# A change to a kernel

A Trainium2 kernel in raw Bass. Each change is traced through the code before it is run; then its result is given, and at the end why.

## The inputs

From the reference program:

~~~python
kernel_name = 'mk_metaformer_d1_conv_nhwc128_2ec4f1'
~~~

The reference program's inputs, by name, type and shape:

~~~text
x: float32 [4, 32, 128, 128]
L0_conv_key_w: float32 [1, 16, 16, 9, 2]
L0_conv_key_skip_w: float32 [1, 16]
L0_conv_key_skip_b: float32 [16]
L0_conv_query_w: float32 [1, 16, 16, 9, 2]
L0_conv_query_skip_w: float32 [1, 16]
L0_conv_query_skip_b: float32 [16]
L0_conv_value_w: float32 [1, 16, 16, 9, 2]
L0_conv_value_skip_w: float32 [1, 16]
L0_conv_value_skip_b: float32 [16]
L0_conv_proj_w: float32 [16, 1, 32, 17, 2]
L0_conv_proj_skip_w: float32 [16, 1]
L0_conv_proj_skip_b: float32 [1]
L0_conv_norm1_g: float32 [1]
L0_conv_norm1_b: float32 [1]
L0_conv_attn_norm_g: float32 [1]
L0_conv_attn_norm_b: float32 [1]
L0_conv_norm2_g: float32 [1]
L0_conv_norm2_b: float32 [1]
L0_conv_mixer_w1: float32 [1, 1, 32, 17, 2]
L0_conv_mixer_skip_w1: float32 [1, 1]
L0_conv_mixer_skip_b1: float32 [1]
L0_conv_mixer_norm_g1: float32 [1]
L0_conv_mixer_norm_b1: float32 [1]
L0_conv_mixer_w2: float32 [1, 1, 32, 17, 2]
L0_conv_mixer_skip_w2: float32 [1, 1]
L0_conv_mixer_skip_b2: float32 [1]
L0_conv_mixer_norm_g2: float32 [1]
L0_conv_mixer_norm_b2: float32 [1]
L0_conv_mixer_out_g: float32 [1]
L0_conv_mixer_out_b: float32 [1]
L0_ffn_W: float32 [128, 128]
L0_ffn_V: float32 [128, 128]
L0_ffn_gamma: float32 [128]
L0_ffn_beta: float32 [128]
~~~

## The kernel

This version passes the check below. Parts that the changes do not touch are left out, as marked.

~~~python
from contextlib import ExitStack
import numpy as np
import concourse.bass as bass
from concourse import mybir
F32 = mybir.dt.float32
I32 = mybir.dt.int32
ALU = mybir.AluOpType
ACT = mybir.ActivationFunctionType
AX = mybir.AxisListType
NT, H, W = 128, 128, 128
NB, TB = 4, 32
NH, HG = 16, 4
MH, MW = 32, 16
MODES = MW * 2 * MH
LH, LW = 16, 8
NF = 65
PIX = H * W
LN_C_EPS, EPS = 1e-6, 1e-5
XC = 8
XR = H // XC
LN_POOL = [8, 8, 12, 12, 12, 12, 12, 8]
G4 = NT // 4
P2_T = 12
P2_MOVE = 128
P1_T = 4
P1_N = NT // P1_T
P1_AT = [4 * c + k for c in range(XC) for k in (*range(LN_POOL[c] // 4, 4), *range(LN_POOL[c] // 4))]
LN_POOL_N = [sum(LN_POOL[:c]) // 4 for c in range(XC + 1)]
LN_ACT_N = [4 * c - LN_POOL_N[c] for c in range(XC + 1)]
LAG_P2, LAG_M2 = 5, 7
MIX_RING = 5
XN_OUT = 4 * ["xn_0_3"] + 2 * ["xn_4_5"] + 2 * ["xn_6_7"]
MIX_ACT = 4
XA_AFTER = {3: (0,), 11: (1,), 15: (2,), 23: (3,), 27: (4,), 31: (5, 6, 7)}
LAG_TR, LAG_MV, LAG_W, LAG_WX, LAG_SQ = 6, 7, 8, 9, 10
STEPS, BURN = 16, 8
G0_EARLY, WARM = 11, 4
BM_ACT, LEAD, WARM_2 = 2, 6, 3
ROOTS_1 = XC + 6
Z3_OF = {1: (0, 4), 2: (0, 2, 4)}
GUESS = 0.5
Q = H // STEPS
CHUNKS = TB * Q
GR = NB
TOL = 1e-5
FUNCS = [("c", 0), ("c", 32)] + [("c", k) for k in range(1, 32)] + [("s", k) for k in range(1, 33)]
ROWS = ([("c", k) for k in range(33)] + [("s", k) for k in range(1, 33)]
        + [("c", k) for k in range(33, 65)] + [("s", k) for k in range(33, 64)])
SCALARS = ["norm1_g", "attn_norm_g", "attn_norm_b", "norm2_g", "norm2_b", "mixer_norm_g1",
           "mixer_norm_b1", "mixer_norm_g2", "mixer_out_g", "mixer_out_b", "mixer_skip_w1",
           "mixer_skip_b1", "mixer_skip_w2"]
ROW_AT = {n: (i, 1) for i, n in enumerate(SCALARS)}
for _i, _n in enumerate(["query_skip_w", "key_skip_w", "value_skip_w", "proj_skip_w"]):
    ROW_AT[_n] = (len(SCALARS) + NH * _i, NH)
ROW_W = len(SCALARS) + 4 * NH
ROW_AT["mixer_w1"] = (ROW_W, MH * 17 * 2)
ROW_AT["mixer_w2"] = (ROW_W + MH * 17 * 2, MH * 17 * 2)
ROW_N = ROW_W + 2 * MH * 17 * 2
def constants():
    n = np.arange(128)
    def func(f, k):
        a = 2 * np.pi * n * k / 128
        return np.cos(a) if f == "c" else np.sin(a)
    half = np.array([2 ** -0.5 if f == "c" and k in (0, 32) else 1 for f, k in FUNCS])
    basis = np.stack([func(f, k) * (2 ** -0.5 if f == "c" and k in (0, 64) else 1) for f, k in ROWS], 1) / 128
    gram = np.stack([func(f, k) for f, k in FUNCS[:64]], 1) / 128 * half[:64] * 16
# ... lines 67 to 100 left out
CONST, CONST_AT = constants()
def metaformer(nc, t, out):
# ... lines 103 to 106 left out
    with ctx:
        def sb(name, shape, dt=F32):
            return ctx.enter_context(nc.sbuf_tensor(name, shape, dt))
        def sem(name):
            return ctx.enter_context(nc.semaphore(name))
        PS = ctx.enter_context(nc.psum_tensor("PS", [128, 8, 512], F32))
        CST = sb("CST", [128, CONST.shape[1]])
        def const(name):
            a, n = CONST_AT[name]
            return CST[:, a:a + n]
# ... lines 117 to 119 left out
        def const_on(name, n):
            a = CONST_AT[name][0]
            return CST[:, a:a + n]
# ... lines 123 to 126 left out
        BIG3 = sb("BIG3", [128, PIX])
        SML = sb("SML", [128, 2624])
        FLAG = sb("FLAG", [1, 1], I32)
        def flat(a):
            n = 1
            for k in a.shape:
                n *= k
            names = "abcde"[:len(a.shape)]
            v = a.rearrange(" ".join(names) + " -> (" + " ".join(names) + ")") if len(names) > 1 else a
            return v.unsqueeze(0)
# ... lines 137 to 142 left out
        a0 = BIG2[:, :].rearrange("h (t w) -> h t w", w=W)
# ... lines 144 to 162 left out
        edge_t = SML[0:64, 512:640]
        gx = SML[:, 640:768]
        fold = BIG3[:, 11972:12004]
        modes0_fn = BIG3[0:64, 12004:12036]
        row_var = SML[:, 1600:1728]
        pswv = BIG3[:, 12304:12320]
        PRM = BIG3[:, 12544:12544 + ROW_N]
        gf = BIG3[:, 12416:12544]
        t0 = BIG3[:, 14800:15824]
        prob_t = BIG3[:, 15824:16336].rearrange("p (g t) -> p g t", g=4)
        scr = BIG3[:, 0:512].rearrange("t (n s) -> t n s", s=TB)
        prob = BIG3[:, 512:1024].rearrange("t (n s) -> t n s", s=TB)
        stmp = BIG3[:, 1024:1536].rearrange("t (n s) -> t n s", s=TB)
        g_s = BIG3[:, 1536:1664]
        cbd = BIG3[:, 1664:1792]
        cf = BIG3[:, 1792:1920]
        k1x = BIG3[:, 1920:2048]
        c32 = BIG3[:, 2048:2080]
        g_c = BIG3[:, 2080:2112]
        smax = BIG3[:, 2112:2128]
        ssum = BIG3[:, 2128:2144]
        cx = BIG3[:, 14800:15824]
        sq_dump = BIG3[:, 0:1024]
        xrep = BIG3[:, 4192:10336].rearrange("p (b w k h) -> p b w k h", b=4, k=3, h=MH)
        PROD_AT = [(BIG2, 6144 + 1536 * k) for k in range(6)] + [(BIG3, 10336), (BIG3, 2144)]
        def prod(n):
            tile, a = PROD_AT[n % 8]
            return tile[:, a:a + 1536].rearrange("p (w k h) -> p w k h", k=3, h=MH)
        x_mix = BIG3[:, 5632:5632 + 512 * MIX_RING].rearrange("t (k w h) -> t k w h", k=MIX_RING, h=H)
        zt = BIG3[0:64, 0:4096].rearrange("k (t p) -> k t p", p=32)
        ta1 = BIG3[:, 4096:8192].rearrange("k (g n) -> k g n", n=H)
        y_m = BIG3[:, 8192:9216]
        ma = BIG3[:, 9216:10240]
        zw = BIG3[:, 10240:11264]
# ... lines 197 to 206 left out
        def w_bank(g):
            return 2 + g % 2 if g < G4 - 4 else 8 - G4 + g
        def scale_of(g):
            return row_scale[:, g // 4, :, 4 * (g % 4):4 * (g % 4) + 4]
        wx_step = BIG3[:, :].rearrange("d (b q j t) -> d b q j t", b=NB, q=Q, t=TB)
        def wx(g):
            v = BIG3[:, :].rearrange("d (b h t) -> d b h t", b=NB, t=TB)
            return v[:, 4 * g // TB, :, 4 * g % TB:4 * g % TB + 4]
# ... lines 215 to 218 left out
        cft = SML[:, 1024:1152]
        acft = SML[:, 1152:1280]
# ... lines 221 to 236 left out
        def s(name):
            if name not in scn:
                scn[name] = len(scn)
                assert len(scn) <= 54
            return sc[:, scn[name]:scn[name] + 1]
        def prm(name):
            a, n = ROW_AT[name]
            return PRM[:, a:a + n]
        def modes(a):
            return a.rearrange("t (w v h) -> t w v h", v=2, h=MH)
        z3_1 = BIG3[:, 4096:5632].rearrange("t (w k h) -> t w k h", k=3, h=MH)
        z3_2 = BIG3[:, 9216:10752].rearrange("t (w k h) -> t w k h", k=3, h=MH)
        wy_rows = nc.dram_tensor("wy_rows", [NH, 3 * MW * MH], F32).ap()
        rs_rows = nc.dram_tensor("rs_rows", [XC, H, XR], F32).ap()
        xn_tok = nc.dram_tensor("xn_rows", [NT, H, W], F32).ap()
        xn_row = xn_tok.rearrange("t h w -> h t w")
        sems = {}
        def S(name):
            if name not in sems:
                sems[name] = sem(name)
            return sems[name]
        def bank(k):
            return PS[:, k, :]
        cx_ps = PS[:, 0:2, :].rearrange("t a n -> t (a n)")
        y_ps = PS[:, 2:4, :].rearrange("t a n -> t (a n)")
# ... lines 262 to 264 left out
        def four(x, n):
            u, j = n // 2, n % 2
            return x[:, 8 * u:8 * u + 8, :].rearrange("h (a j t) w -> h a j (t w)", a=2, j=2)[:, :, j, :]
        def four_at(n):
            t = 8 * (n // 2) + 2 * (n % 2)
            return [t, t + 1, t + 4, t + 5]
        def columns(g):
            return x_t[:, :, 4 * g:4 * g + 4].rearrange("t h w -> t w h")
        def halves(k):
            return bank(k).rearrange("h (a x) -> h a x", a=2)
        def emptied(e, name, n):
            if (n + 1) // 2:
                e.wait_ge(S(name + "_act"), (n + 1) // 2)
            if n // 2:
                e.wait_ge(S(name + "_dve"), n // 2)
        def empty(e, name, n0, n1, move):
            act = e is scalar_engine
            for n in range(n0, n1):
                if (n % 2 == 0) == act:
                    e.wait_ge(S(name + "_filled"), n + 1)
                    move(e, n).then_inc(S(name + ("_act" if act else "_dve")), 1)
        def copy(e, o, i):
            return e.activation(o, i, ACT.Copy) if e is scalar_engine else e.tensor_copy(o, i)
        def move_rs(e, n):
            b, t = P1_T * P1_AT[n] // TB, P1_T * P1_AT[n] % TB
            return copy(e, rs[:, b, :, t:t + P1_T], PS[:, n % 4, :].rearrange("w (t f) -> w f t", t=P1_T))
        def mode_parts():
            v = PS[:, 4:6, :].rearrange("t a (k s v w) -> t s w v (a k)", k=8, s=2, v=2)
            yield slice(0, 16), v[:, 0]
            yield slice(31, 16, -1), v[:, 1, :, :, 1:16]
            yield slice(16, 17), v[:, 1, :, :, 0:1]
        def move_rx(e, n):
            return copy(e, rx[:, 4 * n:4 * n + 4, :].rearrange("f j t -> f (j t)"), bank(n % 4))
        def move_zt(base):
            return lambda e, n: copy(e, zt[:, :, 4 * n:4 * n + 4],
                                     PS[0:64, base + n % 4, :].rearrange("k (p t) -> k t p", p=4))
        def move_ta(ta, base):
            return lambda e, n: copy(e, ta[:, 4 * n:4 * n + 4, :].rearrange("k g n -> k (g n)"),
                                     bank(base + n % 4))
        def move_p2(e, n):
            k = P2_N[n]
            return copy(e, p2[:, :, P2_T * n:P2_T * n + k],
                        PS[:, 6 + n % 2, 0:33 * k].rearrange("w (t f) -> w f t", f=33))
        def move_lnw(e, n):
            return copy(e, ln_w[:, n % 2].rearrange("w (h t) -> w h t", t=4),
                        bank(n % 2).rearrange("w (t h) -> w h t", t=4))
        def at(states, g, j):
            return states[:, :, bass.ds(j, 1), TB * g:TB * g + TB]
        def start_kept(g):
            a, b = TB * g, TB * g + TB
            last = y_s[:, :, STEPS - 1, a:b]
            yield start_a[:, 1:Q, a:b], last[:, 0:Q - 1, :]
            yield start_a[:, 0, a + 1:b], last[:, Q - 1, 0:TB - 1]
        def sums(g, dj):
            return PS[:, g + GR * dj, 0:Q * TB].rearrange("d (q j t) -> d q j t", q=Q, t=TB)
        def unrolled(n, turn):
            for i in range(1, n):
                turn(i)
        def recur(e, sweep, results=None, judge=None):
            def looped(n, turn):
                with e.Fori(1, n) as i:
                    turn(i)
# ... lines 327 to 350 left out
        def _(sp):
# ... lines 352 to 367 left out
            for n in range(NH):
                sp.dma_start(wr[TB * (n % HG):TB * (n % HG) + TB, n // HG].rearrange("s w k h -> s (w k h)"),
                             wy_rows[n:n + 1, :].to_broadcast([TB, 3 * MW * MH])).then_inc(S("rep_w"), 16)
            sp.wait_ge(S("ts"), 3)
            for b in range(NB):
                for n in range(HG):
                    sp.dma_start(xrep[TB * n:TB * n + TB, b].rearrange("s w k h -> s (w k h)"),
                                 ts[TB * b:TB * b + TB].rearrange("t w k h -> t (w k h)")).then_inc(S("rep_x_01" if b < 2 else "rep_x_23"), 16)
            for name in ("mixer_w1", "mixer_w2"):
                a, n = ROW_AT[name]
                sp.dma_start(PRM[:, a:a + n], flat(t[name]).to_broadcast([128, n])).then_inc(S("mixer_in"), 16)
            sp.wait_ge(S("xn_0_3"), 64)
            sp.wait_ge(S("xn_4_5"), 32)
# ... lines 381 to 383 left out
            for c in range(XC):
                if c % 2 == 0:
                    sp.wait_ge(S("gram"), c // 2 + 1)
                rows = slice(XR * c, XR * c + XR)
                sp.dma_start(x_t[:, rows, :], xn_tok[:, rows, :]).then_inc(S("xt_in"), 16)
            for c in range(XC):
                sp.wait_ge(S("ln2_coef"), c + 1)
                sp.dma_start(rs_rows[c], ln_r[:, XR * c:XR * c + XR]).then_inc(S("rs_out"), 16)
                sp.wait_ge(S("rs_out"), 16 * (c + 1))
                sp.dma_start(row_scale[:, c].rearrange("d h t -> d (h t)"),
                             flat(rs_rows[c]).to_broadcast([128, H * XR])).then_inc(S("rs_in"), 16)
            def results(turn):
                for g in range(G4):
                    sp.wait_ge(S("result"), turn * G4 + g + 1)
                    sp.dma_start(out_row[:, 4 * g:4 * g + 4, :],
                                 a0[:, 4 * g:4 * g + 4, :]).then_inc(S("stored"), 16)
            results(0)
            sp.wait_ge(S("judged"), 1)
# ... lines 402 to 407 left out
        def _(pool):
            seq = [0]
            def link(ins):
                seq[0] += 1
                ins.then_inc(S("pool_seq"), 1)
                pool.wait_ge(S("pool_seq"), seq[0])
# ... lines 414 to 416 left out
            last.then_inc(S("qk_c"), 1)
            for c in range(XC):
                pool.wait_ge(S("ln_coef"), c + 1)
                for n in range(XR * c, XR * c + LN_POOL[c]):
                    last = pool.tensor_scalar(x_h[:, n, :], x_h[:, n, :], ln_r[:, n:n + 1],
                                              ln_b[:, n:n + 1], ALU.mult, ALU.add)
                    if n % P1_T == P1_T - 1:
                        last.then_inc(S("ln_pool"), 1)
            pool.memset(gf, 0.0).then_inc(S("gf_zero"), 1)
            pool.wait_ge(S("prod"), 2 * NH)
            pool.wait_ge(S("xt_in"), 16 * XC)
            for g in range(32):
                if g % MIX_ACT != MIX_ACT - 1:
                    if g >= MIX_RING:
                        pool.wait_ge(S("mix_filled"), g + 1 - MIX_RING)
                    pool.tensor_copy(x_mix[:, g % MIX_RING], columns(g)).then_inc(S("x_mix_pool"), 1)
            pool.wait_ge(S("kap"), 1)
            pool.wait_ge(S("a0"), 32)
            pool.wait_ge(S("mix_filled"), 32)
            for g in range(G4):
                v = slice(4 * g, 4 * g + 4)
                pool.tensor_tensor(m1[:, v, :], a0[:, v, :], kap[:, v].unsqueeze(2).to_broadcast([128, 4, W]),
                                   ALU.mult).then_inc(S("ka0"), 1)
                for c in XA_AFTER.get(g, ()):
                    pool.wait_ge(S("ka0"), 4 * c + 4)
                    v = slice(XR * c, XR * c + XR)
                    pool.dma_start(a0[:, v, :], x_row[:, v, :], accum_op=ALU.add).then_inc(S("xa"), 16)
            pool.wait_ge(S("xa"), 16 * XC)
            pool.wait_ge(S("bet"), 1)
            for i in range(G4 + 1):
# ... lines 447 to 453 left out
                if i:
                    v = slice(4 * i - 4, 4 * i)
                    pool.wait_ge(S("bm1"), i)
                    pool.wait_ge(S("bm1_act"), i)
                    pool.tensor_tensor(a0[:, v, :], a0[:, v, :], m1[:, v, :], ALU.add).then_inc(S("xm"), 1)
            pool.wait_ge(S("g0"), 1)
            pool.wait_ge(S("root_of"), ROOTS_1 + XC)
            for g in range(G4):
                pool.wait_ge(S("lnw_filled"), g + 1)
# ... lines 463 to 472 left out
        def _(pe):
            def mm(o, l, rhs, start=True, stop=True, **k):
                return pe.matmul(o, l, rhs, start=start, stop=stop, **k)
            def tr(o, i):
                n = i.partition_size() if callable(i.partition_size) else i.partition_size
                return pe.matmul(o, i, ident[0:n, 0:n], is_transpose=True, start=True, stop=True)
            def gram(b, q0, q1):
                for q in range(q0, q1):
                    v = rs[:, b, 4 * q:4 * q + 4, :].rearrange("w f t -> w (f t)")
                    last = mm(PS[:, 7, 128 * b:128 * b + 128], v, v, q == 0, q == 31)
                if q1 == 32:
                    last.then_inc(S("gram"), 1)
            pe.wait_ge(S("basis_in"), 16)
            pe.wait_ge(S("ffn_in"), 16 * 4)
# ... lines 487 to 529 left out
            def low_gram(j0, j1):
                for j in range(j0, j1):
                    f = rx[0:64 if j == 0 else 128, j, :]
                    mm(PS[:, 0, 0:128], f, f, j == 0, False)
# ... lines 534 to 552 left out
            def attend(hg, ks=(0, 1)):
                for k in ks:
                    pe.wait_ge(S("prod"), 2 * HG * hg + HG * (k + 1))
                    for a in range(2):
                        for b in range(NB):
                            tb = slice(TB * b, TB * b + TB)
                            v = prod(4 * hg + b)[:, 8 * k:8 * k + 8]
                            rhs = v[:, :, 0::2, :] if a else v[:, :, 1:2, :].to_broadcast([128, 8, 2, MH])
                            last = mm(PS[tb, 2 + k, :], prob_t[:, hg, tb], rhs, hg == 0 and a == 0,
                                      hg == 3 and a == 1, skip_group_check=True)
                return last
            gram(1, 12, 32)
            gram(2, 0, 14)
            pe.wait_ge(S("prob"), 1)
            for k in range(4):
                last = tr(PS[:, 4, 128 * k:128 * k + 128], prob[:, 4 * k:4 * k + 4, :])
            last.then_inc(S("pt_filled"), 1)
            gram(2, 14, 26)
            pe.wait_ge(S("prob_t"), 1)
            attend(0).then_inc(S("prod_used"), 1)
            pe.wait_ge(S("cbd"), 1)
            tr(PS[:, 6, 0:128], cbd).then_inc(S("c_filled"), 1)
            gram(2, 26, 32)
            gram(3, 0, 6)
            attend(1).then_inc(S("prod_used"), 1)
            pe.wait_ge(S("cft"), 1)
            tr(PS[:, 6, 128:256], cft).then_inc(S("cf_filled"), 1)
            for k in range(2):
                last = mm(bank(k), cft, t0[:, 512 * k:512 * k + 512])
            last.then_inc(S("cx_filled"), 1)
            gram(3, 6, 20)
            attend(2).then_inc(S("prod_used"), 1)
            gram(3, 20, 32)
            attend(3, [0])
            pe.wait_ge(S("gx"), 1)
            pe.wait_ge(S("cf"), 1)
            for b in range(NB):
                tb = slice(TB * b, TB * b + TB)
                last = mm(PS[tb, 6, 0:32], fold, gx[:, tb])
            last.then_inc(S("gf_filled"), 1)
            attend(3, [1])
            mm(PS[0:1, 7, 0:1], ones[0:1, 0:1], ones[0:1, 0:1]).then_inc(S("y_filled"), 1)
            pe.wait_ge(S("gf"), 1)
            mm(PS[:, 6, 256:384], cft, gf).then_inc(S("k1_filled"), 1)
            pe.wait_ge(S("dg"), 1)
            mm(PS[:, 6, 384:512], ones, dg).then_inc(S("bc_filled"), 1)
            def transposes(i, z3, n, zb):
                if n in Z3_OF[i]:
                    pe.wait_ge(S(f"z3_{i}"), Z3_OF[i].index(n) + 1)
                for p in range(4 * n, 4 * n + 4):
                    part, w = p // 16, p % 16
                    last = tr(PS[0:64, zb + n % 4, 128 * (p % 4):128 * (p % 4) + 128], z3[:, w, 1 - part:3 - part, :])
                last.then_inc(S(f"zt{i}_filled"), 1)
            def rows(i, ta, tb, n0=0, n1=8):
                for n in range(n0, n1):
                    if n >= 4:
                        emptied(pe, f"ta{i}", n - 3)
                    for g in range(4 * n, 4 * n + 4):
                        last = mm(PS[:, tb + n % 4, 128 * (g % 4):128 * (g % 4) + 128],
                                  zt[:, 4 * g:4 * g + 4, :], fr[0:64, :])
                    last.then_inc(S(f"ta{i}_filled"), 1)
            pe.wait_ge(S("acft"), 1)
            for g in range(32):
                if g >= 4:
                    pe.wait_ge(S("a0"), g - 3)
                if g % MIX_ACT == MIX_ACT - 1:
                    pe.wait_ge(S("x_mix_act"), (g + 1) // MIX_ACT)
                else:
                    pe.wait_ge(S("x_mix_pool"), g + 1 - (g + 1) // MIX_ACT)
                for w in range(4):
                    last = mm(PS[:, 4 + g % 4, 128 * w:128 * w + 128], x_mix[:, g % MIX_RING, w, :], acft)
                last.then_inc(S("mix_filled"), 1)
                if g == 3:
                    pe.wait_ge(S("kap_dg"), 1)
                    mm(PS[:, 3, 0:128], ones, dg).then_inc(S("kap_filled"), 1)
                if g >= 24:
                    n = g - 24
                    if n == 0:
                        pe.wait_ge(S("kap"), 1)
                    if n >= 4:
                        pe.wait_ge(S("zt1"), n - 3)
                    transposes(1, z3_1, n, 0)
            pe.wait_ge(S("zt1"), 8)
            rows(1, ta1, 0)
            emptied(pe, "ta1", 8)
            pe.wait_ge(S("a0"), 32)
            def pair(u, ta, banks, filled):
                for a in range(2):
                    for j in range(2):
                        rows = slice(64 * j, 64 * j + 64)
                        last = mm(PS[:, banks[j], 256 * a:256 * a + 256], ta[rows, 2 * u + a, :],
                                  block_w[rows, 256 * j:256 * j + 256])
                        if a:
                            last.then_inc(S(filled), 1)
            for turn in range(0, G4 + LAG_P2, 4):
# ... lines 648 to 676 left out
            def skip_factors(n):
                if n == 4:
                    pe.wait_ge(S("dg2"), 1)
                    mm(PS[:, 3, 128:256], ones, dg)
                    pe.wait_ge(S("z0"), 1)
                    tr(PS[0:64, 3, 256:384], z0).then_inc(S("z0t_filled"), 1)
                if n == 7:
                    pe.wait_ge(S("z0t"), 1)
                    mm(PS[:, 3, 384:512], fr[0:64, :], z0t).then_inc(S("g0_filled"), 1)
# ... lines 686 to 729 left out
            def from_last(g):
                a, b = TB * g, TB * g + TB
                last = y_s[:, :, STEPS - 1, a:b]
                mm(PS[:, g, 0:1], v_t, s("zero"))
                mm(PS[:, g, 1:TB], v_t, last[:, Q - 1, 0:TB - 1])
                return mm(PS[:, g, TB:Q * TB], v_t, last[:, 0:Q - 1, :])
            def sweep(k0, j0, turns):
                for dj in range(0 if j0 == 0 else 1, 2):
                    for g in range(GR):
                        pe.wait_ge(S("state"), GR * (k0 + dj - 1) + g + 1)
                        (mm(sums(g, dj), v_t, at(y_s, g, j0)) if dj else from_last(g)).then_inc(S("vy"), 1)
                def turn(i):
                    for dj in range(2):
                        for g in range(GR):
                            pe.wait_ge(S("state"), i * (2 * GR) + (GR * (k0 + dj) + g + 1 - GR))
                            mm(sums(g, dj), v_t, at(y_s, g, i * 2 + (j0 + dj - 1))).then_inc(S("vy"), 1)
                turns((STEPS - j0) // 2, turn)
            def results(turn):
                for g in range(G4):
                    if turn or g >= 8:
                        pe.wait_ge(S("result"), turn * G4 + g - 7)
                    if turn == 0 and g < 2 * GR:
                        pe.wait_ge(S("state"), GR * (BURN + STEPS - 1) + max(1, g + 1 - GR))
                    for j in range(4):
                        last = tr(PS[:, g % 8, 128 * j:128 * j + 128],
                                  y_s[:, :, :, 4 * g + j].rearrange("d q j -> d (q j)"))
                    last.then_inc(S("yt_filled"), 1)
            def judge(p):
                pe.wait_ge(S("gap"), 1)
                tr(PS[0:1, 0, 0:128], s("gap")).then_inc(S("gap_filled"), 1)
            recur(pe, sweep, results, judge)
        @block.scalar
        def _(act):
            def load_table(function):
                act.activation(sc[0:1, 59:60], ident[0:1, 0:1], function)
            roots = [0]
            def root(o, i, eps=None):
                roots[0] += 1
                act.wait_ge(S("root_of"), roots[0])
                if eps is None:
                    act.activation(o, i, ACT.Sqrt).then_inc(S("root"), 1)
                else:
                    act.activation(o, i, ACT.Sqrt, bias=s(eps)).then_inc(S("root"), 1)
            def spectra(c):
                for n in range(4 * c, 4 * c + 4):
                    act.wait_ge(S("rs_filled"), n + 1)
                    move_rs(act, n).then_inc(S("rs"), 1)
# ... lines 777 to 785 left out
            act.dma_start(v_t, t["V"]).then_inc(S("ffn_in"), 16)
            act.dma_start(s("gamma"), t["gamma"].unsqueeze(1)).then_inc(S("ffn_in"), 16)
            act.dma_start(s("beta"), t["beta"].unsqueeze(1)).then_inc(S("ffn_in"), 16)
            for name, (a, n) in ROW_AT.items():
                if n <= NH:
                    act.dma_start(PRM[:, a:a + n], flat(t[name]).to_broadcast([128, n])).then_inc(S("prm"), 16)
            root(ln_r[:, 0:XR], row_var[:, 0:XR], "eps_c")
            for c in range(XC):
# ... lines 794 to 801 left out
                if c == 0:
                    act.wait_ge(S("wt_filled"), 1)
                    act.activation(aqk.rearrange("m k n -> m (k n)"), PS[:, 4, 0:64], ACT.Copy)
                    act.activation(w_t, PS[:, 5, 0:128], ACT.Copy)
                    act.activation(v_t, PS[:, 5, 128:256], ACT.Copy).then_inc(S("wt"), 1)
                if c:
                    spectra(c - 1)
# ... lines 809 to 830 left out
            act.wait_ge(S("pt_filled"), 1)
            act.activation(prob_t.rearrange("p g t -> p (g t)"), bank(4), ACT.Copy).then_inc(S("prob_t"), 1)
            load_table(ACT.Sqrt)
            act.wait_ge(S("cx_filled"), 1)
            act.activation(cx, cx_ps, ACT.Copy).then_inc(S("cx"), 1)
            act.wait_ge(S("cx"), 1)
            act.activation(sq_dump, cx, ACT.Square, accum_out=s("p_cx")).then_inc(S("p_cx"), 1)
            act.wait_ge(S("gram"), 4)
            for i in range(4):
                q = slice(TB * i, TB * i + TB)
                last = act.activation(gx[q, :].rearrange("p (b t) -> p b t", b=NB),
                                      PS[q, 7, :].rearrange("p (b i t) -> p b i t", b=NB, i=4)[:, :, i, :],
                                      ACT.Copy, scale=256.0)
            last.then_inc(S("gx"), 1)
            act.wait_ge(S("gf_filled"), 1)
            act.wait_ge(S("gf_zero"), 1)
            for b in range(NB):
                tb = slice(TB * b, TB * b + TB)
                last = act.activation(gf[tb, tb], PS[tb, 6, 0:32], ACT.Copy)
            last.then_inc(S("gf"), 1)
            act.wait_ge(S("ma"), 1)
            act.activation(ztmp, ma, ACT.Square, accum_out=s("p_ma")).then_inc(S("p_ma"), 1)
            def mix_columns(g):
                act.activation(x_mix[:, g % MIX_RING], columns(g), ACT.Copy).then_inc(S("x_mix_act"), 1)
            act.wait_ge(S("xt_in"), 16 * XC)
            mix_columns(MIX_ACT - 1)
            root(s("al"), s("rt"))
            root(s("rm"), s("rt"))
            for g in range(32):
                if g == 6:
                    act.wait_ge(S("zw"), 1)
                    act.activation(ztmp, zw, ACT.Square, accum_out=s("p_z1")).then_inc(S("p_z1"), 1)
                if g == 14:
                    root(s("r1"), s("rt"))
                act.wait_ge(S("mix_filled"), g + 1)
                act.activation(a0[:, :, 4 * g:4 * g + 4],
                               PS[:, 4 + g % 4, :].rearrange("h (w t) -> h t w", w=4), ACT.Copy).then_inc(S("a0"), 1)
                if g % MIX_ACT == MIX_ACT - 1 and g + MIX_ACT < 32:
                    mix_columns(g + MIX_ACT)
            load_table(ACT.Gelu)
            empty(act, "ta1", 0, 8, move_ta(ta1, 0))
            for i in range(G4 + LAG_M2):
                if i < G4:
                    act.wait_ge(S("u_sum"), i + 1)
                    v = four(m1, i)
                    act.activation(v, v, ACT.Gelu, bias=s("cu")).then_inc(S("m1"), 1)
# ... lines 877 to 888 left out
            def bm1_act(g):
                for n in range(4 * g, 4 * g + BM_ACT):
                    last = act.activation(m1[:, n, :], m1[:, n, :], ACT.Copy, scale=bet[:, n:n + 1])
                last.then_inc(S("bm1_act"), 1)
# ... lines 893 to 931 left out
                def turn(i):
                    for dj in range(2):
                        if dj and j0 == 0 and type(i) is int and 2 * i + dj == STEPS - 1:
                            act.wait_ge(S("start_kept"), 2 * GR)
                        for g in range(GR):
                            act.wait_ge(S("vy_wx"), i * (2 * GR) + (GR * (k0 + dj - 1) + g + 1))
                            act.activation(at(y_s, g, i * 2 + (j0 + dj)), sums(g, dj),
                                           ACT.Sigmoid, bias=s("bb")).then_inc(S("state"), 1)
# ... lines 940 to 942 left out
        def _(dve):
            seq = [0]
            def link(ins):
                seq[0] += 1
                ins.then_inc(S("dve_seq"), 1)
                dve.wait_ge(S("dve_seq"), seq[0])
            TT, TS, STT = dve.tensor_tensor, dve.tensor_scalar, dve.scalar_tensor_tensor
            roots = [0]
            def ask_root(i, eps):
                TS(s("rt"), i, eps, None, ALU.add).then_inc(S("root_of"), 1)
            def inv_root(o, i, eps, times=None):
                ask_root(i, eps)
                take_root(o, times)
            def take_root(o, times=None):
                roots[0] += 1
                dve.wait_ge(S("root"), roots[0])
                link(dve.reciprocal(o, o))
                if times is not None:
                    link(TT(o, o, times, ALU.mult))
            def ln_rows(c, src, rows):
                for row in rows:
                    last = dve.bn_stats(ln_st[:, c % 2, row, :], src[:, XR * c + row, :])
                return last
            def ln_moments(c, src, rows, keep):
                st = ln_st[:, c % 2]
                link(ln_rows(c, src, rows))
                d, dd, v = ln_tmp[:, 4, :], ln_tmp[:, 5, :], ln_tmp[:, 6, :]
                TT(ln_tmp[:, 2 + c % 2:7:4 - c % 2, :].rearrange("p k v -> p v k"), st[:, :, 1:3], st[:, :, 4:6], ALU.add)
                link(TT(d, st[:, :, 1], st[:, :, 4], ALU.subtract))
                link(STT(dd, d, 0.25, d, ALU.mult, ALU.mult))
                keep = keep[:, XR * c:XR * c + XR] if keep is not None else ln_tmp[:, c % 2, :]
                STT(keep, v, 1.0 / W, dd, ALU.mult, ALU.add).then_inc(S("root_of"), 1)
            def ln_coefs(c, done):
                roots[0] += 1
                dve.wait_ge(S("root"), roots[0])
                rs, b = ln_r[:, XR * c:XR * c + XR], ln_b[:, XR * c:XR * c + XR]
                link(dve.reciprocal(rs, rs))
                STT(b, ln_tmp[:, 2 + c % 2, :], -0.5, rs, ALU.mult, ALU.mult).then_inc(S(done), 1)
                dve.wait_ge(S(done), c + 1)
# ... lines 982 to 997 left out
            def lows(v):
                return v.rearrange("n w (q h) -> n w q h", h=8)[:, :, 0::3, :]
            def val(part):
                return w_val[:, :, 1:9, part].rearrange("n (k h) w -> n w k h", k=2)
            def proj(part):
                return lows(w_proj[:, :, 1:1 + LW, part].rearrange("n h w -> n w h"))
# ... lines 1004 to 1025 left out
            dve.wait_ge(S("wt"), 1)
            dve.wait_ge(S("prm"), 16 * (len(ROW_AT) - 2))
            wq, wk = prm("query_skip_w"), prm("key_skip_w")
            TT(wqk, wq, wk, ALU.mult)
# ... lines 1030 to 1040 left out
            link(TS(s("v0"), PS[:, 6, 0:1], 1.0 / H, None, ALU.mult))
            dve.wait_ge(S("prm"), 16 * (len(ROW_AT) - 2))
            inv_root(s("s1"), s("v0"), EPS, prm("norm1_g"))
            dve.tensor_copy(s("x0"), s("s1")).then_inc(S("s1"), 1)
            dve.wait_ge(S("xn_4_5"), 32)
            empty(dve, "rx", 0, 8, move_rx)
# ... lines 1047 to 1066 left out
            dve.wait_ge(S("wy3"), 2)
            TS(g_s, PS[:, 0, 0:NT], s("s1"), None, ALU.mult).then_inc(S("g_s"), 1)
            dve.wait_ge(S("g_t_filled"), 1)
            dve.memset(cbd, 0.0)
# ... lines 1071 to 1079 left out
            link(dve.tensor_reduce(smax, scr, AX.X, ALU.max))
            TT(scr, scr, smax.unsqueeze(2).to_broadcast([128, NH, TB]), ALU.subtract).then_inc(S("s_shift"), 1)
            def products(hg, k0=0, b0=0, b1=None):
                if hg >= 2:
                    dve.wait_ge(S("prod_used"), hg - 1)
                for k in range(k0, 2):
                    w = slice(8 * k, 8 * k + 8)
                    for b in range(b0 if k == k0 else 0, NB if k or b1 is None else b1):
                        TT(prod(4 * hg + b)[:, w], xrep[:, b, w], wr[:, hg, w], ALU.mult).then_inc(S("prod"), 1)
                    if b1 is not None:
                        return
            dve.wait_ge(S("rep_w"), 16 * NH)
            dve.wait_ge(S("rep_x_01"), 32 * HG)
            products(0, 0, 0, 2)
            dve.wait_ge(S("s_exp"), 1)
            link(dve.tensor_reduce(ssum, prob, AX.X, ALU.add))
            link(dve.reciprocal(ssum, ssum))
            TT(prob, prob, ssum.unsqueeze(2).to_broadcast([128, NH, TB]), ALU.mult).then_inc(S("prob"), 1)
            dve.wait_ge(S("prob"), 1)
            dve.wait_ge(S("rep_x_23"), 32 * HG)
            products(0, 0, 2)
            link(TT(stmp, prob, pswv.unsqueeze(2).to_broadcast([128, NH, TB]), ALU.mult))
            link(dve.tensor_reduce(c32, stmp.rearrange("t n s -> t s n"), AX.X, ALU.add))
            for b in range(NB):
                tb = slice(TB * b, TB * b + TB)
                last = dve.tensor_copy(cbd[tb, tb], c32[tb, :])
            last.then_inc(S("cbd"), 1)
            products(1)
            dve.wait_ge(S("c_filled"), 1)
            STT(cft, PS[:, 6, 0:NT], s("s1"), ident, ALU.mult, ALU.add).then_inc(S("cft"), 1)
            dve.wait_ge(S("cf_filled"), 1)
            dve.tensor_copy(cf, PS[:, 6, 128:256]).then_inc(S("cf"), 1)
            products(2)
            products(3)
            dve.wait_ge(S("y_filled"), 1)
            TT(ma, cx, y_ps, ALU.add).then_inc(S("ma"), 1)
            dve.wait_ge(S("cf"), 1)
            dve.wait_ge(S("k1_filled"), 1)
            link(TT(k1x, PS[:, 6, 256:384], cf, ALU.mult))
            link(dve.tensor_reduce(s("q"), k1x, AX.X, ALU.add))
            link(TS(s("q"), s("q"), 1.0 / PIX, None, ALU.mult))
            dve.wait_ge(S("p_cx"), 1)
            link(STT(s("q"), s("p_cx"), -2.0, s("q"), ALU.mult, ALU.add))
            dve.wait_ge(S("ma"), 1)
            dve.wait_ge(S("p_ma"), 1)
            link(STT(s("va"), s("p_ma"), 2.0, s("q"), ALU.mult, ALU.add))
            inv_root(s("al"), s("va"), EPS, prm("attn_norm_g"))
            TS(dg, ident, s("al"), None, ALU.mult).then_inc(S("dg"), 1)
            link(dve.tensor_copy(y_m, y_ps))
            link(TT(s("x0"), s("al"), s("al"), ALU.mult))
            link(TT(s("x0"), s("x0"), s("va"), ALU.mult))
            dve.wait_ge(S("bc_filled"), 1)
            TT(acft, cft, PS[:, 6, 384:512], ALU.mult).then_inc(S("acft"), 1)
            inv_root(s("rm"), s("x0"), EPS, prm("norm2_g"))
            link(TT(s("kappa"), s("rm"), prm("mixer_skip_w1"), ALU.mult))
            TS(dg, ident, s("kappa"), None, ALU.mult).then_inc(S("kap_dg"), 1)
            TT(s("sm"), s("rm"), s("al"), ALU.mult)
            dve.wait_ge(S("mixer_in"), 32)
            w1 = prm("mixer_w1").rearrange("t (h w v) -> t v w h", v=2, w=17)[:, :, 1:17, :]
            mam, zwm, ztm, ym = modes(ma), modes(zw), modes(ztmp), modes(y_m)
            TT(zwm[:, :, 0, :], mam[:, :, 0, :], w1[:, 0], ALU.mult)
            TT(zwm[:, :, 1, :], mam[:, :, 0, :], w1[:, 1], ALU.mult)
            TT(ztm[:, :, 0, :], mam[:, :, 1, :], w1[:, 1], ALU.mult)
# ... lines 1143 to 1145 left out
            dve.wait_ge(S("zw"), 1)
            link(TS(y_m, y_m, s("al"), None, ALU.mult))
            dve.wait_ge(S("kap_filled"), 1)
            dve.tensor_copy(kap, PS[:, 3, 0:NT]).then_inc(S("kap"), 1)
            link(TT(s("x0"), s("sm"), s("sm"), ALU.mult))
            dve.wait_ge(S("p_z1"), 1)
# ... lines 1152 to 1185 left out
            k2, mean1 = prm("mixer_skip_w2"), s("mean1")
            def x1_copies(bk, k0, n):
                v = PS[:, bk, 0:68 * n].rearrange("t (k s w) -> t s k w", s=2, w=34)
                dve.tensor_copy(x1m[:, k0:k0 + n].rearrange("t h v w -> t h (v w)"), v[:, 0])
                return dve.tensor_copy(x1m[:, 32 - k0:32 - k0 - n:-1].rearrange("t h v w -> t h (v w)"), v[:, 1])
            def z2_products(*parts):
                for h in parts:
                    for part in range(2):
                        TT(z2[:, h, part, :], x1m[:, h, 0, :], w2[:, part, h], ALU.mult)
                        last = TT(z2t[:, h, part, :], x1m[:, h, 1, :], w2[:, 1 - part, h], ALU.mult)
                link(last)
                for h in parts:
                    TT(z2[:, h, 0, :], z2[:, h, 0, :], z2t[:, h, 0, :], ALU.subtract)
                    last = TT(z2[:, h, 1, :], z2[:, h, 1, :], z2t[:, h, 1, :], ALU.add)
                return last
# ... lines 1201 to 1257 left out
            for i in range(G4 + LAG_WX):
# ... lines 1259 to 1271 left out
                if i % 4 == 1 and 0 <= i // 4 - 1 < XC:
                    c = i // 4 - 1
                    roots[0] += 1
                    dve.wait_ge(S("root"), roots[0])
                    rs = ln_r[:, XR * c:XR * c + XR]
                    dve.reciprocal(rs, rs).then_inc(S("ln2_coef"), 1)
# ... lines 1278 to 1301 left out
            def add_z(b, dj, j):
                STT(sums(b, dj), wx_step[:, b, :, bass.ds(j, 1), :], s("bs"), sums(b, dj),
                    ALU.mult, ALU.add).then_inc(S("vy_wx"), 1)
            def sweep(k0, j0, turns):
                for dj in range(0 if j0 == 0 else 1, 2):
                    for g in range(GR):
                        dve.wait_ge(S("vy"), GR * (k0 + dj - 1) + g + 1)
                        add_z(g, dj, j0 + dj)
                def turn(i):
                    for dj in range(2):
                        for g in range(GR):
                            dve.wait_ge(S("vy"), i * (2 * GR) + (GR * (k0 + dj - 1) + g + 1))
                            add_z(g, dj, i * 2 + (j0 + dj))
                turns((STEPS - j0) // 2, turn)
# ... lines 1316 to 1331 left out
            def results(turn):
                if turn:
                    dve.wait_ge(S("stored"), 16 * G4)
                for g in range(G4):
                    dve.wait_ge(S("yt_filled"), turn * G4 + g + 1)
                    dve.wait_ge(S("x1_g0"), g + 1)
                    v = a0[:, 4 * g:4 * g + 4, :].rearrange("h t w -> h (t w)")
                    TT(v, v, bank(g % 8), ALU.subtract if turn == 1 else ALU.add).then_inc(S("result"), 1)
            recur(dve, sweep, results, judge)
_NAMES = ["x", "L0_conv_key_w", "L0_conv_key_skip_w", "L0_conv_query_w", "L0_conv_query_skip_w",
# ... lines 1342 to 1347 left out
def kernel(**inputs):
# ... lines 1349 to 1352 left out
    for name in _NAMES + ["const"]:
        a = np.ascontiguousarray(CONST if name == "const" else inputs[name])
        arrays[f"in_{name}"] = a
        tensors[name.replace("L0_conv_", "").replace("L0_ffn_", "")] = nc.dram_tensor(
            f"in_{name}", a.shape, mybir.dt.from_np(a.dtype), kind="ExternalInput").ap()
    out = nc.dram_tensor("out_x", inputs["x"].shape, F32, kind="ExternalOutput").ap()
# ... lines 1359 to 1362 left out
~~~

## The check

Each version is built for the chip and then run in the instruction-level simulator with its race detector on. The run must end, and the outputs must be finite and agree with the reference within bounds. A version can fail by a data race, a semaphore race, a deadlock, NaN or inf, wrong values, a read of memory that it has not written, or a refusal by the build. The simulator fills memory that was never written with NaN and refuses most reads of bytes that still belong to an earlier tile. The race detector takes semaphore waits and drains, with what follows from them, as order. Queue order serves between TensorE's matmuls and transposes, except in the row-tile case below; on another engine it does not order a compute instruction's write after an earlier compute instruction's read, whatever the distance. It also counts as data races, when nothing orders them, two engines on one PSUM bank and 32-partition quadrant, reads included; two matmuls from different row tiles of one tiling mode into one bank and quadrant; and two Pool instructions in which different Q7 cores both read or both write the same 16 partitions, the cores being counted from each operand's start partition. A wait on an engine's compute instruction covers its earlier compute instructions. Most reads of SBUF or PSUM bytes last written under another tensor's name are refused, padding included.

## Change 1, to the kernel above

~~~diff
--- before.py
+++ after.py
@@ -31,6 +31,8 @@
 MIX_RING = 5
 XN_OUT = 4 * ["xn_0_3"] + 2 * ["xn_4_5"] + 2 * ["xn_6_7"]
 MIX_ACT = 4
+MIX_C = {0: 4, 1: 5, 2: 7, 3: 0}
+MIX_AL = {4: 6, 5: 1, 6: 4, 7: 5}
 XA_AFTER = {3: (0,), 11: (1,), 15: (2,), 23: (3,), 27: (4,), 31: (5, 6, 7)}
 LAG_TR, LAG_MV, LAG_W, LAG_WX, LAG_SQ = 6, 7, 8, 9, 10
 STEPS, BURN = 16, 8
@@ -176,7 +178,7 @@
         g_s = BIG3[:, 1536:1664]
         cbd = BIG3[:, 1664:1792]
         cf = BIG3[:, 1792:1920]
-        k1x = BIG3[:, 1920:2048]
+        k1x = al_bc = BIG3[:, 1920:2048]
         c32 = BIG3[:, 2048:2080]
         g_c = BIG3[:, 2080:2112]
         smax = BIG3[:, 2112:2128]
@@ -426,12 +428,15 @@
             pool.wait_ge(S("prod"), 2 * NH)
             pool.wait_ge(S("xt_in"), 16 * XC)
             for g in range(32):
+                if g == 4:
+                    pool.wait_ge(S("acft"), 1)
                 if g % MIX_ACT != MIX_ACT - 1:
                     if g >= MIX_RING:
                         pool.wait_ge(S("mix_filled"), g + 1 - MIX_RING)
                     pool.tensor_copy(x_mix[:, g % MIX_RING], columns(g)).then_inc(S("x_mix_pool"), 1)
             pool.wait_ge(S("kap"), 1)
-            pool.wait_ge(S("a0"), 32)
+            pool.wait_ge(S("a0"), 28)
+            pool.wait_ge(S("a0_c"), 4)
             pool.wait_ge(S("mix_filled"), 32)
             for g in range(G4):
                 v = slice(4 * g, 4 * g + 4)
@@ -573,16 +578,14 @@
             pe.wait_ge(S("cbd"), 1)
             tr(PS[:, 6, 0:128], cbd).then_inc(S("c_filled"), 1)
             gram(2, 26, 32)
-            gram(3, 0, 6)
+            gram(3, 0, 32)
             attend(1).then_inc(S("prod_used"), 1)
             pe.wait_ge(S("cft"), 1)
             tr(PS[:, 6, 128:256], cft).then_inc(S("cf_filled"), 1)
             for k in range(2):
                 last = mm(bank(k), cft, t0[:, 512 * k:512 * k + 512])
             last.then_inc(S("cx_filled"), 1)
-            gram(3, 6, 20)
             attend(2).then_inc(S("prod_used"), 1)
-            gram(3, 20, 32)
             attend(3, [0])
             pe.wait_ge(S("gx"), 1)
             pe.wait_ge(S("cf"), 1)
@@ -594,6 +597,18 @@
             mm(PS[0:1, 7, 0:1], ones[0:1, 0:1], ones[0:1, 0:1]).then_inc(S("y_filled"), 1)
             pe.wait_ge(S("gf"), 1)
             mm(PS[:, 6, 256:384], cft, gf).then_inc(S("k1_filled"), 1)
+            def mix(g, bk, c):
+                if g % MIX_ACT == MIX_ACT - 1:
+                    pe.wait_ge(S("x_mix_act"), (g + 1) // MIX_ACT)
+                else:
+                    pe.wait_ge(S("x_mix_pool"), g + 1 - (g + 1) // MIX_ACT)
+                for w in range(4):
+                    last = mm(PS[:, bk, 128 * w:128 * w + 128], x_mix[:, g % MIX_RING, w, :], c)
+                last.then_inc(S("mix_filled"), 1)
+            pe.wait_ge(S("gx"), 1)
+            pe.wait_ge(S("cx"), 1)
+            for g, bk in MIX_C.items():
+                mix(g, bk, cft)
             pe.wait_ge(S("dg"), 1)
             mm(PS[:, 6, 384:512], ones, dg).then_inc(S("bc_filled"), 1)
             def transposes(i, z3, n, zb):
@@ -612,19 +627,17 @@
                                   zt[:, 4 * g:4 * g + 4, :], fr[0:64, :])
                     last.then_inc(S(f"ta{i}_filled"), 1)
             pe.wait_ge(S("acft"), 1)
-            for g in range(32):
-                if g >= 4:
-                    pe.wait_ge(S("a0"), g - 3)
-                if g % MIX_ACT == MIX_ACT - 1:
-                    pe.wait_ge(S("x_mix_act"), (g + 1) // MIX_ACT)
-                else:
-                    pe.wait_ge(S("x_mix_pool"), g + 1 - (g + 1) // MIX_ACT)
-                for w in range(4):
-                    last = mm(PS[:, 4 + g % 4, 128 * w:128 * w + 128], x_mix[:, g % MIX_RING, w, :], acft)
-                last.then_inc(S("mix_filled"), 1)
-                if g == 3:
+            for g in range(4, 32):
+                if g in (6, 7, 11):
+                    pe.wait_ge(S("a0_c"), {6: 1, 7: 2, 11: 3}[g])
+                elif g >= 8:
+                    pe.wait_ge(S("a0"), 3 if g == 8 else 4 if g <= 10 else g - 7)
+                mix(g, MIX_AL.get(g, 4 + g % 4), acft)
+                if g == 11:
                     pe.wait_ge(S("kap_dg"), 1)
                     mm(PS[:, 3, 0:128], ones, dg).then_inc(S("kap_filled"), 1)
+                if g == 24:
+                    pe.wait_ge(S("a0_c"), 4)
                 if g >= 24:
                     n = g - 24
                     if n == 0:
@@ -635,7 +648,8 @@
             pe.wait_ge(S("zt1"), 8)
             rows(1, ta1, 0)
             emptied(pe, "ta1", 8)
-            pe.wait_ge(S("a0"), 32)
+            pe.wait_ge(S("a0"), 28)
+            pe.wait_ge(S("a0_c"), 4)
             def pair(u, ta, banks, filled):
                 for a in range(2):
                     for j in range(2):
@@ -848,23 +862,28 @@
                 tb = slice(TB * b, TB * b + TB)
                 last = act.activation(gf[tb, tb], PS[tb, 6, 0:32], ACT.Copy)
             last.then_inc(S("gf"), 1)
+            def mix_columns(g):
+                if g >= MIX_RING:
+                    act.wait_ge(S("mix_filled"), g + 1 - MIX_RING)
+                act.activation(x_mix[:, g % MIX_RING], columns(g), ACT.Copy).then_inc(S("x_mix_act"), 1)
+            act.wait_ge(S("prod"), 2 * NH)
+            act.wait_ge(S("xt_in"), 16 * XC)
+            mix_columns(MIX_ACT - 1)
             act.wait_ge(S("ma"), 1)
             act.activation(ztmp, ma, ACT.Square, accum_out=s("p_ma")).then_inc(S("p_ma"), 1)
-            def mix_columns(g):
-                act.activation(x_mix[:, g % MIX_RING], columns(g), ACT.Copy).then_inc(S("x_mix_act"), 1)
-            act.wait_ge(S("xt_in"), 16 * XC)
-            mix_columns(MIX_ACT - 1)
             root(s("al"), s("rt"))
-            root(s("rm"), s("rt"))
-            for g in range(32):
-                if g == 6:
+            mix_columns(2 * MIX_ACT - 1)
+            for g in range(4, 32):
+                if g == 8:
+                    root(s("rm"), s("rt"))
+                if g == 18:
                     act.wait_ge(S("zw"), 1)
                     act.activation(ztmp, zw, ACT.Square, accum_out=s("p_z1")).then_inc(S("p_z1"), 1)
-                if g == 14:
+                if g == 21:
                     root(s("r1"), s("rt"))
                 act.wait_ge(S("mix_filled"), g + 1)
                 act.activation(a0[:, :, 4 * g:4 * g + 4],
-                               PS[:, 4 + g % 4, :].rearrange("h (w t) -> h t w", w=4), ACT.Copy).then_inc(S("a0"), 1)
+                               PS[:, MIX_AL.get(g, 4 + g % 4), :].rearrange("h (w t) -> h t w", w=4), ACT.Copy).then_inc(S("a0"), 1)
                 if g % MIX_ACT == MIX_ACT - 1 and g + MIX_ACT < 32:
                     mix_columns(g + MIX_ACT)
             load_table(ACT.Gelu)
@@ -1107,9 +1126,9 @@
             products(1)
             dve.wait_ge(S("c_filled"), 1)
             STT(cft, PS[:, 6, 0:NT], s("s1"), ident, ALU.mult, ALU.add).then_inc(S("cft"), 1)
+            products(2)
             dve.wait_ge(S("cf_filled"), 1)
             dve.tensor_copy(cf, PS[:, 6, 128:256]).then_inc(S("cf"), 1)
-            products(2)
             products(3)
             dve.wait_ge(S("y_filled"), 1)
             TT(ma, cx, y_ps, ALU.add).then_inc(S("ma"), 1)
@@ -1125,12 +1144,19 @@
             link(STT(s("va"), s("p_ma"), 2.0, s("q"), ALU.mult, ALU.add))
             inv_root(s("al"), s("va"), EPS, prm("attn_norm_g"))
             TS(dg, ident, s("al"), None, ALU.mult).then_inc(S("dg"), 1)
-            link(dve.tensor_copy(y_m, y_ps))
+            dve.tensor_copy(y_m, y_ps).then_inc(S("y_m"), 1)
+            dve.wait_ge(S("bc_filled"), 1)
+            TT(acft, cft, PS[:, 6, 384:512], ALU.mult).then_inc(S("acft"), 1)
+            link(dve.tensor_copy(al_bc, PS[:, 6, 384:512]))
+            dve.wait_ge(S("y_m"), 1)
+            for g, bk in MIX_C.items():
+                dve.wait_ge(S("mix_filled"), g + 1)
+                TT(a0[:, :, 4 * g:4 * g + 4], PS[:, bk, :].rearrange("h (w t) -> h t w", w=4),
+                   al_bc.unsqueeze(2).to_broadcast([128, NT, 4]), ALU.mult).then_inc(S("a0_c"), 1)
             link(TT(s("x0"), s("al"), s("al"), ALU.mult))
             link(TT(s("x0"), s("x0"), s("va"), ALU.mult))
-            dve.wait_ge(S("bc_filled"), 1)
-            TT(acft, cft, PS[:, 6, 384:512], ALU.mult).then_inc(S("acft"), 1)
-            inv_root(s("rm"), s("x0"), EPS, prm("norm2_g"))
+            ask_root(s("x0"), EPS)
+            take_root(s("rm"), prm("norm2_g"))
             link(TT(s("kappa"), s("rm"), prm("mixer_skip_w1"), ALU.mult))
             TS(dg, ident, s("kappa"), None, ALU.mult).then_inc(S("kap_dg"), 1)
             TT(s("sm"), s("rm"), s("al"), ALU.mult)
~~~

### Trace

1. Hunks in order.
- Constants: MIX_C = {0:4, 1:5, 2:7, 3:0} and MIX_AL = {4:6, 5:1, 6:4, 7:5}, both g to PSUM bank.
- `al_bc` becomes a second name for the k1x slice BIG3[:, 1920:2048].
- Pool: before g=4 a wait on acft; after the loop a0 >= 28 and a0_c >= 4.
- PE: gram(3) is done in one piece before attend(1).
- PE: `mix` is defined; waits on gx and cx; groups 0 to 3 use cft, before `wait dg`.
- PE: groups 4 to 31 use acft, with new waits on a0_c and a0; kap_filled moves to g=11; end waits 28 and 4.
- ACT: mix_columns gains a ring wait and waits on prod and xt_in; root rm moves to g=8, p_z1 to g=18, r1 to g=21; banks follow MIX_AL.
- DVE: products(2) goes before cf; y_m gets its own semaphore; acft and then al_bc are read from bank 6; four scaled moves into a0 increment a0_c; rm is asked for after them.

2. Arithmetic of the early groups. The matmul gives [h, t] per w through cft. The DVE move multiplies by al_bc[h, t], which is the `ones` by `dg` product, al of column t in every row. acft is cft times the same row. So a0 columns 0 to 15 receive the same quantity up to rounding. Shapes: [128, 128, 4] on all three operands. One input is PSUM, the other SBUF, which VectorE may take.

3. gram(3, 0, 32) and products(2). Does the reorder block? products(2) waits prod_used 1, from attend(0). PE attend(1) needs prod 16, from products(1), which precedes. cf_filled follows attend(1) and cft, both available. attend(2) needs prod 24, now queued before the cf wait. gf_filled waits cf. No cycle. Bank 7 holds the gram until ACT's gx, and PE waits gx before its y_filled write there.

4. Banks of groups 0 to 3. Bank 4 was last read by ACT for prob_t, and attend(0) waited on prob_t. Bank 5 has no printed reader near this point; its earlier readers precede the products chain as far as printed. Bank 7 was read for gx, waited. Bank 0 was read by ACT for cx, and `pe.wait_ge(S("cx"), 1)` closes it. That closes bank 1 for g=5 too.

5. x_mix ring. Slots are g % 5 in BIG3 5632 to 8192, over xrep. DVE's last xrep read is product 32. Pool and ACT both wait prod 32 and xt_in 128. Pool g=5 takes slot 0 after mix_filled 1; ACT g=7 takes slot 2 after mix_filled 3; g=11 takes slot 1 after mix_filled 7. Each names the previous user g-5. Closed.

6. PE groups 4 to 31, bank by bank.
- g=6, bank 4: a0_c >= 1, group 0 moved.
- g=7, bank 5: a0_c >= 2.
- g=8, bank 4: a0 >= 3 covers ACT's groups 4, 5, 6.
- g=9, bank 5: a0 >= 4 covers group 7; g=10, bank 6, is covered by it for group 4.
- g=11, bank 7: a0_c >= 3.
- g=12: a0 >= 5, which is group 8; g=31: a0 >= 24, group 27.
- g=5, bank 1: nothing since cx.
- g=24: a0_c >= 4 frees bank 0 for the transposes.
That leaves g=4, bank 6.

7. Who still reads bank 6 when g=4 is issued? PE writes PS[:, 6, 384:512] for bc_filled. DVE then runs
`TT(acft, cft, PS[:, 6, 384:512], ALU.mult).then_inc(S("acft"), 1)`
`link(dve.tensor_copy(al_bc, PS[:, 6, 384:512]))`.
The second read comes after the acft increment. PE waits `pe.wait_ge(S("acft"), 1)`, then calls mix(4, 6, acft). Inside, g=4 waits x_mix_pool >= 4 + 1 - 1 = 4. Its four matmuls write bank 6, columns 0 to 511; w=3 overwrites exactly 384:512.

8. Does the x_mix_pool wait order the copy? Pool's fourth increment is its g=4 copy, which waits only `pool.wait_ge(S("acft"), 1)` and no mix_filled, since 4 < 5. That reaches back to acft and no further. The link increments dve_seq, which only DVE waits on. The a0_c increments do follow the copy, but PE's first wait on a0_c is at g=6, two groups later. PE's waits before acft (dg, gx, cx, gf) are all earlier in time than bc_filled. So no path runs from the al_bc copy to the g=4 matmuls.

9. Would the Pool copy's length help in time? It moves 512 elements per partition after acft, longer than a 128-element DVE copy, so the values may well come out right. Duration is not order, though. A wait on acft covers DVE's earlier instructions, not the later copy. The Trainium skill's PSUM page asks that banks be guarded by semaphore per bank and quadrant, for any engine pair. Here all four quadrants are shared, and even the bytes overlap.

10. al_bc lifetime. k1x is read by the linked reduce before al_bc is written. The copy is linked before the scaled moves read it. zt (BIG3 0:4096) overwrites it later, after zt1_filled, which PE posts only after a0_c >= 4. Closed.

11. y_m and bank 3. The y_m copy is waited on before the scaled moves, and kap_dg comes later, so PE's bank 3 write at g=11 follows the read.

12. Roots and deadlock. ACT order is al, rm, r1. rm at ACT g=8 needs only DVE's a0_c moves, whose mix_filled 4 precedes acft. PE g=11 waits kap_dg, which needs rm, taken by ACT before it waits mix_filled 9. p_z1 at 18 and r1 at 21 lie before PE's transposes at 24. Part of the code between is left out, but no printed cycle appears.

13. Final a0 counts: ACT gives 28, DVE 4, and both Pool and PE wait on both. Closed.

14. Weighing: one fault stands, in PSUM bank 6 between DVE's al_bc read and PE's group 4 matmuls. It lacks order on every schedule, though it may not disturb values. The forecast is a report of a data race on that bank.

Verdict before the run: it fails with a data race (chance of passing: 7 in 100).

### Result

The version failed with a data race.

~~~text
PsumBankConflict: PSUM bank conflict (core 0): PE WRITE(PS) and the earlier DVE READ(PS) both use PSUM bank 6, partitions 0-31, and nothing orders them: the earlier instruction is DVE instruction #301 and engine PE is only synchronized with DVE instructions through #300.
Prior Instruction I-4647 : DVE TensorCopy out=[dt.float32@BIG3_set+1920:[[16384, 128], [1, 128]]] in=[dt.float32@PS_set+3456:[[4096, 128], [1, 128]]]  update:S[dve_seq]++1
Current Instruction I-1292 :  PE Matmult wait:S[x_mix_pool]>=4 out=[dt.float32@PS_set+3072:[[4096, 128], [1, 128]]] in=[dt.float32@SML_set+1152:[[2624, 128], [1, 128]], dt.float32@BIG3_set+7680:[[16384, 128], [1, 128]]] start_tensor_calc=True stop_tensor_calc=True tile_size=(128, 128) tile_position=(0, 0) 
~~~

## Trying a fix

Steps 7 and 8 already found it: DVE #301 is the `al_bc` copy of bank 6 (`PS` 3456 = 6 * 512 + 384), PE knows DVE through #300, the `acft` product, and I-1292 is group 4's matmul `w` = 0 at `PS` 3072. The `acft` increment must follow both bank reads.

~~~diff
--- before.py
+++ after.py
@@ -1147,6 +1147,6 @@
             dve.tensor_copy(y_m, y_ps).then_inc(S("y_m"), 1)
             dve.wait_ge(S("bc_filled"), 1)
+            link(dve.tensor_copy(al_bc, PS[:, 6, 384:512]))
             TT(acft, cft, PS[:, 6, 384:512], ALU.mult).then_inc(S("acft"), 1)
-            link(dve.tensor_copy(al_bc, PS[:, 6, 384:512]))
             dve.wait_ge(S("y_m"), 1)
             for g, bk in MIX_C.items():
~~~

With the copy ahead of the product, PE's wait on `acft` covers both DVE reads of bank 6 before group 4 writes it. The linked copy needs only `bc_filled` and the finished `k1x` reduce, so it adds no cycle, and every semaphore count stays. The printed bank handovers of the other groups hold. What remains is a second fault that this one hid, in `a0`, in `ztmp` or at a left-out line; that risk looks small. Chance of passing: 88 in 100.

The patched version passed the check.

The pass confirms that `acft`, posted after both reads, orders them before group 4; the patched version was not run on a chip. It cures the fault and keeps the whole change. It gives up one overlap: the `acft` product, Pool's g=4 copy and PE's group 4 now wait for the linked `al_bc` copy. A wait in PE before `mix(4, 6, acft)` on a semaphore of that copy's own would serve too.

## Why change 1 failed

What decides is the check's rule that a wait on an engine's compute instruction covers its earlier compute instructions and no later one; the simulator's message applies it. Before the change the `acft` product was the only printed read of columns 384 to 511 between `bc_filled` and group 2's matmuls, and it carried the increment itself. Bank 6 was first rewritten by group 2, after PE's wait for acft.

On a chip an overlap would raise `PSUM_COLLISION` and corrupt the read. Between the acft post and the matmul stands a Pool copy of 512 elements per partition, against 128 for the DVE copy, so an actual overlap looks unlikely; not run.

The trace in hindsight. The forecast was right, and steps 7 and 8 decided it. Step 4 on bank 5 and step 12 on the root order rest partly on left-out lines. The patched version's pass under this check bears out the closings in steps 3 to 6 and 10 to 13, as far as the simulator goes.

To carry over. When a second read of a PSUM bank is added behind an instruction that already posts the release, check that the writer of that bank waits for an increment on the last read or on a later compute instruction of the reading engine; a wait routed through a third engine carries, of the reader's work, only what that third engine had waited for by then.
